# A change to a kernel

A Trainium2 kernel in raw Bass. Each change is traced through the code before it is run; then its result is given, and at the end why.

## The inputs

From the reference program:

~~~python
kernel_name = 'mk_conv_preact_d2_conv_nhwc256_r4_dc814e'
~~~

The reference program's inputs, by name, type and shape:

~~~text
x: float32 [32, 32, 32, 64]
L0_conv_q: float32 [2, 16]
L0_conv_Wk: float32 [64, 32]
L0_conv_Wv: float32 [64, 32]
L0_conv_Wmlp: float32 [32, 4]
L0_conv_alpha: float32 []
L0_conv_We: float32 [4, 3, 3, 64, 64]
L0_conv_be: float32 [4, 64]
L1_conv_t_in_w: float32 [256, 64]
L1_conv_t_conv_w: float32 [128, 4]
L1_conv_t_conv_b: float32 [128]
L1_conv_t_xproj_w: float32 [36, 128]
L1_conv_t_dt_w: float32 [128, 4]
L1_conv_t_dt_b: float32 [128]
L1_conv_t_A_log: float32 [128, 16]
L1_conv_t_D: float32 [128]
L1_conv_t_out_w: float32 [64, 128]
L1_conv_d_in_w: float32 [256, 64]
L1_conv_d_conv_w: float32 [128, 4]
L1_conv_d_conv_b: float32 [128]
L1_conv_d_xproj_w: float32 [36, 128]
L1_conv_d_dt_w: float32 [128, 4]
L1_conv_d_dt_b: float32 [128]
L1_conv_d_A_log: float32 [128, 16]
L1_conv_d_D: float32 [128]
L1_conv_d_out_w: float32 [64, 128]
~~~

## The kernel

This version passes the check below. Parts that the changes do not touch are left out, as marked.

~~~python
from contextlib import ExitStack
import concourse.bass as bass
from concourse import mybir
IMAGES, SIDE, CH = 32, 32, 64
HEADS, DIM_HEAD, EXPERTS, STEPS = 2, 16, 4, 3
PIX = SIDE * SIDE // 2
ROWS2 = SIDE // 2
INNER, STATES, TAPS = 128, 16, 4
SEQS = PIX // SIDE
UNITS = IMAGES * 4
MAIN, ANTI = 3 * 128, 3 * 64
PHASES = 2 * STEPS
def build(nc, x_in, wk, q, wvT, wmlp, alpha, we, be, mamba_w, out, mid_x, mid_n):
    f32, bf16 = mybir.dt.float32, mybir.dt.bfloat16
    ACT, ALU = mybir.ActivationFunctionType, mybir.AluOpType
    X = mybir.AxisListType.X
    ctx = ExitStack()
    def sb(name, shape, dt=f32):
        return ctx.enter_context(nc.sbuf_tensor(name, shape, dt))
    def sem(name):
        return ctx.enter_context(nc.semaphore(name))
    with ctx:
        ident = sb("ident", [128, 128])
# ... lines 24 to 27 left out
        select = sb("select", [128, 2 * STATES, 128], bf16)
# ... lines 29 to 48 left out
        wd = [sb(f"wd{m}", [128, 1]) for m in range(2)]
        wo = [sb(f"wo{m}", [128, CH]) for m in range(2)]
# ... lines 51 to 66 left out
        with ExitStack() as setup_ctx:
            p_setup = [setup_ctx.enter_context(nc.psum_tensor(f"p_setup{i}", [128, 512], f32)) for i in range(4)]
            block = setup_ctx.enter_context(nc.Block())
            @block.sync
            def _(sp):
                for dst, src in loads:
                    sp.dma_start(dst, src).then_inc(weights_loaded, 16)
                sp.wait_ge(weights_loaded, 16 * len(loads))
            @block.gpsimd
            def _(pool):
                def place(ap, fill, base, pattern, count):
                    nc.gpsimd.affine_select(out=ap, in_=ap, compare_op=ALU.not_equal, fill=fill, base=base,
                                            pattern=pattern, channel_multiplier=1).then_inc(const_built, 1)
                    pool.wait_ge(const_built, count)
                pool.wait_ge(const_memset, 5)
                place(ident[:], 1.0, 0, [[-1, 128]], 1)
                place(neg_swap[:, 0:64], -1.0, -64, [[-1, 64]], 2)
                place(neg_swap[:, 64:128], -1.0, 0, [[-1, 64]], 3)
                n = 3
                for off in (0, 1, 64, 65):
                    n += 1
                    place(group_mean[:].rearrange("p (a g k) -> p a g k", a=2, k=2), 0.25, -off,
                          [[0, 2], [-2, 32], [0, 2]], n)
                for off in (0, 64, 96):
                    n += 1
                    place(select[:], 1.0, -off, [[-1, 2 * STATES], [0, 128]], n)
            @block.vector
            def _(dve):
                nc.vector.memset(ident[:], 0.0).then_inc(const_memset, 1)
                nc.vector.memset(neg_swap[:], 0.0).then_inc(const_memset, 1)
                nc.vector.memset(group_mean[:], 0.0).then_inc(const_memset, 1)
                nc.vector.memset(select[:], 0.0).then_inc(const_memset, 1)
                nc.vector.memset(ones[:], 1.0).then_inc(const_memset, 1)
                nc.vector.memset(same_par[:], 0.0).then_inc(dve_chain, 1)
                nc.vector.memset(tie[:], 0.0).then_inc(dve_chain, 1)
                dve.wait_ge(dve_chain, 2)
                nc.vector.memset(same_par[0:64, 0:64], 1.0)
                nc.vector.memset(same_par[64:128, 64:128], 1.0).then_inc(dve_chain, 1)
                for e in range(1, EXPERTS):
                    nc.vector.memset(tie[:, e, 0:e], 1.0).then_inc(dve_chain, 1)
                dve.wait_ge(weights_loaded, 16 * len(loads))
                nc.vector.tensor_tensor(wk_sb[:], wk_sb[:], q_sb[:], ALU.mult).then_inc(dve_chain, 1)
                dve.wait_ge(dve_chain, 7)
                nc.vector.reduce_sum(kq[:], wk_sb[:].rearrange("p (n d) -> p n d", n=HEADS), X).then_inc(dve_chain, 1)
                dve.wait_ge(dve_chain, 8)
                for n in range(HEADS):
                    nc.vector.tensor_scalar(score_w[:, n, :], same_par[:], kq[:, n:n + 1], DIM_HEAD ** -0.5,
                                            ALU.mult, ALU.mult)
                nc.vector.tensor_scalar(gain[:, 2:3], gain[:, 0:1], 0.0, None, ALU.max).then_inc(dve_chain, 1)
                dve.wait_ge(dve_chain, 9)
                dve.wait_ge(gain_act, 3)
                nc.vector.tensor_tensor(gain[:, 3:4], gain[:, 1:2], gain[:, 2:3], ALU.add)
                dve.wait_ge(small_products, 4)
                for n in range(HEADS):
                    nc.vector.tensor_copy(route_w[:, n, :], p_setup[n][:, 0:EXPERTS])
                dve.wait_ge(a_exp, 2)
                for m in range(2):
                    nc.vector.tensor_copy(wdt[m][:], p_setup[2 + m][:, 0:128])
                    nc.vector.tensor_scalar(wa[m][:], wa[m][:], -1.0, None, ALU.mult)
            @block.scalar
            def _(act):
                act.wait_ge(weights_loaded, 16 * len(loads))
                nc.scalar.activation(gain[:, 1:2], gain[:, 0:1], ACT.Abs).then_inc(gain_act, 1)
                act.wait_ge(gain_act, 1)
                nc.scalar.activation(gain[:, 1:2], gain[:, 1:2], ACT.Exp, scale=-1.0).then_inc(gain_act, 1)
                act.wait_ge(gain_act, 2)
                nc.scalar.activation(gain[:, 1:2], gain[:, 1:2], ACT.Ln, bias=1.0).then_inc(gain_act, 1)
                for m in range(2):
                    nc.scalar.activation(wa[m][:], wa[m][:], ACT.Exp).then_inc(a_exp, 1)
            @block.tensor
            def _(pe):
                pe.wait_ge(weights_loaded, 16 * len(loads))
                for n in range(HEADS):
                    nc.tensor.matmul(p_setup[n][:, 0:EXPERTS], wv_sb[:, n, :], wmlp_sb[:, n, :],
                                     start=True, stop=True).then_inc(small_products, 1)
                for m in range(2):
                    nc.tensor.matmul(p_setup[2 + m][:, 0:128], wdt_in[m][:], wdt_out[m][:],
                                     start=True, stop=True).then_inc(small_products, 1)
        stage1(nc, x_in, mid_x, mid_n, dict(
            neg_swap=neg_swap, ones=ones, group_mean=group_mean, tie=tie, score_w=score_w, route_w=route_w,
# ... lines 147 to 149 left out
def stage1(nc, x_in, mid_x, mid_n, c):
    f32 = mybir.dt.float32
    ACT, ALU = mybir.ActivationFunctionType, mybir.AluOpType
    X = mybir.AxisListType.X
    BODIES = IMAGES // 4
    LINKS = 190
    ctx = ExitStack()
    with ctx:
        def sb(name, shape, dt=f32):
            return ctx.enter_context(nc.sbuf_tensor(name, shape, dt))
        def sem(name):
            return ctx.enter_context(nc.semaphore(name))
# ... lines 162 to 183 left out
        parts = sb("parts", [128, 2 * HEADS * EXPERTS + 2 * HEADS])
        NP = 2 * HEADS * EXPERTS
# ... lines 186 to 200 left out
        p_score = [ctx.enter_context(nc.psum_tensor(f"p_score{a}", [128, HEADS, 512], f32)) for a in range(2)]
        p_conv = [ctx.enter_context(nc.psum_tensor(f"p_conv{a}", [128, 512], f32)) for a in range(2)]
        p_small = ctx.enter_context(nc.psum_tensor("p_small", [128, 512], f32))
        P_SWAP, P_SUM, P_MEAN, P_VAR = (slice(0, 4), slice(16, 16 + NP + 4), slice(64, 66), slice(80, 82))
# ... lines 205 to 243 left out
        def _(sp):
            fetched, done = (loaded_x, loaded_y), (stored_x, stored_y)
            def fetch(body, g):
                for a in range(2):
                    sp.dma_start(x0[g][a][:], x_in[4 * body + 2 * g + a]).then_inc(fetched[g], 16)
            def store(body, g):
                sp.wait_ge(x_out, 2 * body + g + 1)
                for a in range(2):
                    sp.dma_start(mid_x[4 * body + 2 * g + a], x1[g][a][:]).then_inc(done[g], 16)
                    sp.dma_start(mid_n[4 * body + 2 * g + a], xn[g][a][:]).then_inc(done[g], 16)
            for g in range(2):
                fetch(0, g)
            with sp.Fori(0, BODIES - 1) as i:
                for g in range(2):
                    store(i, g)
                    sp.wait_ge(done[g], 64 * i + 64)
                    fetch(i + 1, g)
            for g in range(2):
                store(BODIES - 1, g)
                sp.wait_ge(done[g], 64 * BODIES)
        @block.tensor
        def _(pe):
            def group_sums(n):
                pe.wait_ge(gn_mean_in, n + 1)
                nc.tensor.matmul(p_small[:, P_MEAN], c["group_mean"][:], moments[:, :, 0],
                                 start=True, stop=True).then_inc(gn_mean, 1)
                pe.wait_ge(gn_var_in, n + 1)
                nc.tensor.matmul(p_small[:, P_VAR], c["group_mean"][:], gn[:, 2, :],
                                 start=True, stop=True).then_inc(gn_var, 1)
            def score(i, k):
                g, t = k % 2, k // 2
                for a in range(2):
# ... lines 276 to 279 left out
                    for n in range(HEADS):
                        mm = nc.tensor.matmul(p_score[a][:, n, :], c["score_w"][:, n, :], xc[g][a][:],
                                              start=True, stop=True)
                    mm.then_inc(score_done, 1)
            def swap(i, k):
                pe.wait_ge(top_ready, i * PHASES + k + 1)
                nc.tensor.matmul(p_small[:, P_SWAP], c["neg_swap"][:], top[:].rearrange("p a n -> p (a n)"),
                                 start=True, stop=True).then_inc(swap_done, 1)
            def total(i, k):
                pe.wait_ge(parts_ready, i * PHASES + k + 1)
                nc.tensor.matmul(p_small[:, P_SUM], c["ones"][:], parts[:],
                                 start=True, stop=True).then_inc(sum_done, 1)
            def conv(i, k, a):
                g = k % 2
                P = i * PHASES + k
# ... lines 295 to 302 left out
                for w, src in ((w_main, padded), (w_anti, shifted)):
                    for dx in range(3):
                        mm = nc.tensor.matmul(p_conv[a][:], w[g][a][:, dx, :], src[g][a][:, :, dx:dx + SIDE],
                                              start=(n == 0), stop=(n == 5))
                        n += 1
                mm.then_inc(conv_done, 1)
            with pe.Fori(0, BODIES) as i:
                group_sums(4 * i)
# ... lines 311 to 326 left out
        def _(act):
            def group_root(n):
                act.wait_ge(gn_v, n + 1)
                nc.scalar.activation(gn[:, 4, :], gn[:, 3, :], ACT.Ln).then_inc(gn_ln, 1)
                act.wait_ge(gn_ln, n + 1)
                nc.scalar.activation(gn[:, 5, :], gn[:, 4, :], ACT.Exp, scale=-0.5).then_inc(gn_rs, 1)
            def step_out(i, k):
                g = k % 2
                for a in range(2):
                    act.wait_ge(conv_done, (i * PHASES + k) * 2 + a + 1)
                    nc.scalar.activation(xc[g][a][:], p_conv[a][:], ACT.Identity,
                                         bias=bias[g][:, a:a + 1]).then_inc(x_step, 1)
            nc.scalar.preload_act_table_set("natural_log_exp_and_others")
            with act.Fori(0, BODIES) as i:
                group_root(4 * i)
                group_root(4 * i + 1)
                for k in range(PHASES):
                    P = i * PHASES + k
                    act.wait_ge(neg_top_ready, P + 1)
                    for a in range(2):
                        for n in range(HEADS):
                            ex = nc.scalar.activation(attn[a][:, n, :], p_score[a][:, n, :], ACT.Exp,
                                                      bias=neg_top[:, a, n:n + 1],
                                                      accum_out=parts[:, NP + 2 * a + n:NP + 2 * a + n + 1])
                        ex.then_inc(exp_done, 1)
                    act.wait_ge(wexp_in, P + 1)
                    nc.scalar.activation(prob[:], logit[:], ACT.Exp, scale=1.0 / 1.5).then_inc(wexp_done, 1)
                    if 1 <= k <= PHASES - 2:
                        step_out(i, k - 1)
                    act.wait_ge(wsel_ready, P + 1)
                    for a in range(2):
                        act.wait_ge(w_ready, 2 * P + a + 1)
                        nc.scalar.mul(mix0[a][:], c["we"][:, 0, :], wsel[:, a, 0:1])
                        nc.scalar.mul(mix1[a][:], c["we"][:, 1, :], wsel[:, a, 1:2]).then_inc(mix01, 1)
                group_root(4 * i + 2)
                group_root(4 * i + 3)
        @block.gpsimd
        def _(pool):
            for g in range(2):
                for a in range(2):
                    nc.gpsimd.memset(w_anti[g][a][:], 0.0).then_inc(zeroed, 1)
                    nc.gpsimd.memset(shifted[g][a][:], 0.0).then_inc(zeroed, 1)
            pool.wait_ge(zeroed, 8)
            nc.gpsimd.memset(pool_scrap[:], 0.0).then_inc(w_ready, 2)
            nc.gpsimd.memset(pool_scrap2[:], 0.0).then_inc(shifted_ready, 2)
            with pool.Fori(0, BODIES) as i:
                for k in range(PHASES):
                    g, P = k % 2, i * PHASES + k
                    for a in range(2):
                        pool.wait_ge(mix_ready, 2 * P + a + 1)
                        nc.gpsimd.tensor_tensor(w_main[g][a][:].rearrange("p d c -> p (d c)"), mix0[a][:, 0:MAIN],
                                                mix1[a][:, 0:MAIN], ALU.add).then_inc(w_main_done, 1)
                        pool.wait_ge(w_main_done, 2 * P + a + 1)
                        for par in range(2):
                            rows, cols = slice(64 * par, 64 * par + 64), slice(64 - 64 * par, 128 - 64 * par)
                            nc.gpsimd.tensor_tensor(
                                w_anti[g][a][rows, :, cols],
                                mix0[a][rows, MAIN:].rearrange("p (d c) -> p d c", d=3),
                                mix1[a][rows, MAIN:].rearrange("p (d c) -> p d c", d=3),
                                ALU.add).then_inc((w_even_done, w_ready)[par], 1)
                            pool.wait_ge((w_even_done, w_ready)[par], 2 * P + a + 1 + 2 * par)
                    for a in range(2):
                        pool.wait_ge(modul_ready, 2 * P + a + 1)
                        m3 = modul[a][:].rearrange("p (j w) -> p j w", j=ROWS2)
                        x3 = xc[g][a][:].rearrange("p (j w) -> p j w", j=ROWS2)
                        nc.gpsimd.tensor_tensor(shifted[g][a][0:64, 0:ROWS2 - 1, 1:SIDE + 1], m3[0:64, 1:, :],
                                                x3[0:64, 1:, :], ALU.mult).then_inc(shifted_even_done, 1)
                        pool.wait_ge(shifted_even_done, 2 * P + a + 1)
                        nc.gpsimd.tensor_tensor(shifted[g][a][64:128, 1:ROWS2, 1:SIDE + 1], m3[64:128, :ROWS2 - 1, :],
                                                x3[64:128, :ROWS2 - 1, :], ALU.mult).then_inc(shifted_ready, 1)
                        if a == 0 or k < PHASES - 1:
                            pool.wait_ge(shifted_ready, 2 * P + a + 3)
        @block.vector
        def _(dve):
# ... lines 401 to 437 left out
            def phase(i, k):
                g, t = k % 2, k // 2
                P = i * PHASES + k
# ... lines 441 to 458 left out
                for a in range(2):
                    pt = nc.vector.tensor_tensor(
                        parts[:, 8 * a:8 * a + 8].rearrange("p (n e) -> p n e", n=HEADS), c["route_w"][:],
                        pooled[:, 2 * a:2 * a + 2].unsqueeze(2).broadcast_to([128, HEADS, EXPERTS]), ALU.mult)
                pt.then_inc(parts_ready, 1)
                dve.wait_ge(sum_done, P + 1)
                chain(nc.vector.reciprocal(r[:], p_small[:, 16 + NP:16 + NP + 4]))
                nc.vector.tensor_scalar(kmap[:], r[:], float(CH * PIX), c["gain"][:, 3:4], ALU.mult, ALU.mult)
                chain(nc.vector.tensor_tensor(
                    logit_n[:].rearrange("p a n e -> p (a n) e"), p_small[:, 16:16 + NP].rearrange("p (m e) -> p m e", e=4),
                    r[:].unsqueeze(2).broadcast_to([128, 4, EXPERTS]), ALU.mult))
                chain(nc.vector.tensor_tensor(logit[:], logit_n[:, :, 0, :], logit_n[:, :, 1, :], ALU.add))
                chain(nc.vector.scalar_tensor_tensor(logit[:], logit[:], float(CH), allowed[g][:], ALU.mult, ALU.mult))
                chain(nc.vector.tensor_tensor(logit[:], logit[:], penalty[g][:], ALU.add))
                chain(nc.vector.reduce_max(col[:, 0, :], logit[:], X))
                def per_image(j):
                    return col[:, j, :].unsqueeze(2).broadcast_to([128, 2, EXPERTS])
# ... lines 476 to 493 left out
                for a in range(2):
# ... lines 495 to 499 left out
                    dve.wait_ge(modul_ready, 2 * P + a + 1)
                    nc.vector.tensor_tensor(padded[g][a][:, :, 1:SIDE + 1],
                                            modul[a][:].rearrange("p (j w) -> p j w", j=ROWS2),
                                            xc[g][a][:].rearrange("p (j w) -> p j w", j=ROWS2),
# ... lines 504 to 533 left out
def stage2(nc, mid_x, mid_n, out, c):
    f32, bf16 = mybir.dt.float32, mybir.dt.bfloat16
    ACT, ALU = mybir.ActivationFunctionType, mybir.AluOpType
    ident, select, wi, wc, wcb, wbc, wdt, wdtb, wa, wd, wo = (
        c[k] for k in ("ident", "select", "wi", "wc", "wcb", "wbc", "wdt", "wdtb", "wa", "wd", "wo"))
    N = STATES
    HALF = SIDE // 2
    ROWS, COLS = 0, 1
    BODIES = IMAGES - 2
    ctx = ExitStack()
    with ctx:
        def sb(name, shape, dt=f32):
            return ctx.enter_context(nc.sbuf_tensor(name, shape, dt))
        def ps(name):
            return ctx.enter_context(nc.psum_tensor(name, [128, 512], f32))
        def sem(name):
            return ctx.enter_context(nc.semaphore(name))
        norm_in = sb("norm_in", [128, PIX])
        resid = sb("resid", [128, PIX])
        rows_out = sb("rows_out", [128, SIDE, ROWS2])
        cols_in = sb("cols_in", [128, SIDE, ROWS2])
        result = sb("result", [128, ROWS2, SIDE])
        two, four = range(2), range(4)
        xi = sb("xi", [128, SEQS, SIDE])
        gate = [sb(f"gate{b}", [128, PIX]) for b in two]
        xconv = [sb(f"xconv{b}", [128, PIX]) for b in two]
        soft = sb("soft", [128, PIX])
        relu = sb("relu", [128, PIX])
        dt = [sb(f"dt{b}", [128, SEQS, SIDE]) for b in two]
        dtx = [sb(f"dtx{b}", [128, PIX]) for b in two]
        parts = [sb(f"bcparts{b}", [128, PIX], bf16) for b in two]
        rest = sb("rest", [128, PIX])
        drive = [sb(f"drive{b}", [128, PIX]) for b in two]
        state = [sb(f"state{b}", [128, PIX]) for b in four]
        c_sb = [sb(f"c_sb{b}", [128, PIX]) for b in four]
        read = [sb(f"read{b}", [128, PIX]) for b in four]
        y_skip = [sb(f"y_skip{b}", [128, PIX]) for b in two]
        gated = [sb(f"gated{b}", [128, PIX]) for b in two]
        p_a, p_b = ps("p_a"), ps("p_b")
        p_B = [ps("p_B0"), ps("p_B1")]
        p_C = ps("p_C")
        p_decay = [ps("p_decay0"), ps("p_decay1")]
        p_y = ps("p_y")
        norm_loaded = sem("norm_loaded")
        resid_loaded = sem("resid_loaded")
        out_stored = sem("out_stored")
        xz_done = sem("xz_done")
        even_in = sem("even_in")
        xi_copied = sem("xi_copied")
        tap0_done = sem("tap0_done")
        taps_done = sem("taps_done")
        gate_ready = sem("gate_ready")
# ... lines 586 to 592 left out
        part_copied = sem("part_copied")
        rest_ready = sem("rest_ready")
        parts_ready = sem("parts_ready")
        b_done = sem("b_done")
        c_done = sem("c_done")
        c_copied = sem("c_copied")
        decay_done = sem("decay_done")
        drive_done = sem("drive_done")
        scan_done = sem("scan_done")
        read_done = sem("read_done")
        y_added = sem("y_added")
        skip_done = sem("skip_done")
        gated_done = sem("gated_done")
        proj_done = sem("proj_done")
        left = sem("left")
        cols_ready = sem("cols_ready")
        decay_zeroed = sem("decay_zeroed")
        def ge(eng, s, value):
            if not isinstance(value, int) or value > 0:
                eng.wait_ge(s, value)
        def each_unit(eng, slot):
            first = [(ROWS, v % 2, v // 2) for v in range(4)]
            last = [(COLS, v % 2, IMAGES - 2 + v // 2) for v in range(4)]
            def around(i):
                return [(ROWS, 1, i + 1), (COLS, 0, i), (COLS, 1, i), (ROWS, 0, i + 2), (ROWS, 1, i + 2),
                        (COLS, 0, i + 1)]
            for v in range(4):
                slot(v, v % 2, first[v - 1] if v else None, first[v], (first + [(COLS, 0, 0)])[v + 1])
            with eng.Fori(0, BODIES) as i:
                units = around(i)
                for v in range(4):
                    slot(4 + 4 * i + v, v % 2, units[v], units[v + 1], units[v + 2])
            for v in range(4):
                slot(UNITS - 4 + v, v % 2, last[v - 1] if v else (ROWS, 1, IMAGES - 1), last[v],
                     last[v + 1] if v < 3 else None)
        block = ctx.enter_context(nc.Block())
        @block.sync
        def _(sp):
            sp.dma_start(norm_in[:], mid_n[0]).then_inc(norm_loaded, 16)
            sp.dma_start(resid[:], mid_x[0]).then_inc(resid_loaded, 16)
            for n in (1, 2):
                sp.wait_ge(xz_done, 2 * n)
                sp.dma_start(norm_in[:], mid_n[n]).then_inc(norm_loaded, 16)
            with sp.Fori(0, BODIES - 1) as i:
                sp.wait_ge(left, 4 * i + 6)
                sp.dma_start(out[i], result[:].rearrange("p j w -> p (j w)")).then_inc(out_stored, 16)
                sp.wait_ge(xz_done, 4 * i + 8)
                sp.dma_start(norm_in[:], mid_n[i + 3]).then_inc(norm_loaded, 16)
                sp.wait_ge(out_stored, 16 * i + 16)
                sp.dma_start(resid[:], mid_x[i + 1]).then_inc(resid_loaded, 16)
            for n in range(BODIES - 1, IMAGES):
                sp.wait_ge(left, 4 * n + 6 if n < IMAGES - 1 else UNITS)
                sp.dma_start(out[n], result[:].rearrange("p j w -> p (j w)")).then_inc(out_stored, 16)
                sp.wait_ge(out_stored, 16 * (n + 1))
                if n < IMAGES - 1:
                    sp.dma_start(resid[:], mid_x[n + 1]).then_inc(resid_loaded, 16)
        @block.tensor
        def _(pe):
            def project_in(u, unit):
                m, half, image = unit
                if m == ROWS:
                    pe.wait_ge(norm_loaded, 16 * image + 16)
                else:
                    pe.wait_ge(cols_ready, image + 1)
                ge(pe, left, u - 1)
                ge(pe, rest_ready, u)
                x_cols, z_cols = slice(0, INNER), slice(INNER, 2 * INNER)
                if m == ROWS:
                    par = slice(CH * half, CH * half + CH)
                    nc.tensor.matmul(p_a[:], wi[0][par, x_cols], norm_in[par, :], start=True, stop=True)
                    ge(pe, relu_done, u)
                    ge(pe, soft_steps, 3 * u - 2)
                    nc.tensor.matmul(p_b[:], wi[0][par, z_cols], norm_in[par, :],
                                     start=True, stop=True).then_inc(xz_done, 1)
                else:
                    ge(pe, relu_done, u)
                    ge(pe, soft_steps, 3 * u - 2)
                    for p in two:
                        par = slice(CH * p, CH * p + CH)
                        rows_in = cols_in[par, HALF * half:HALF * half + HALF, :]
                        if p:
                            pe.wait_ge(even_in, 2 * image + half + 1)
                        nc.tensor.matmul(p_a[:, 256 * p:256 * p + 256], wi[1][par, x_cols], rows_in,
                                         start=True, stop=True)
                        nc.tensor.matmul(p_b[:, 256 * p:256 * p + 256], wi[1][par, z_cols], rows_in,
                                         start=True, stop=True).then_inc((even_in, xz_done)[p], 1)
            def project_dt_bc(u, b, unit):
                m = unit[0]
                pe.wait_ge(gate_ready, u + 1)
                pe.wait_ge(xconv_ready, u + 1)
                nc.tensor.matmul(p_a[:], wbc[m][:].rearrange("p a n -> p (a n)"), xconv[b][:],
                                 start=True, stop=True).then_inc(bc_done, 1)
                nc.tensor.matmul(p_b[:], wdt[m][:], xconv[b][:], start=True, stop=True).then_inc(dtraw_done, 1)
            def spread(u, b, s):
                if s == 0:
                    pe.wait_ge(parts_ready, u + 1)
                ge(pe, drive_done, N * u + s - 1)
                nc.tensor.matmul(p_B[s % 2][:], select[:, s, :], parts[b][:], start=True, stop=True).then_inc(b_done, 1)
                ge(pe, c_copied, N * u + s)
                nc.tensor.matmul(p_C[:], select[:, N + s, :], parts[b][:], start=True, stop=True).then_inc(c_done, 1)
            def add_state(u, s):
                if s == 0:
                    ge(pe, skip_done, u)
                pe.wait_ge(read_done, N * u + s + 1)
                nc.tensor.matmul(p_y[:], ident[:], read[s % 4][:], start=(s == 0), stop=(s == N - 1)).then_inc(y_added, 1)
            def project_out(u, b, unit, following):
                m, half, _ = unit
                pe.wait_ge(gated_done, u + 1)
                if following:
                    pe.wait_ge(rest_ready, u + 2)
                if m == ROWS:
                    mm = nc.tensor.matmul(p_a[CH * half:CH * half + CH, :], wo[0][:], gated[b][:],
                                          start=True, stop=True)
                else:
                    by_parity = gated[b][:].rearrange("p (n r) -> p n r", r=2)
                    for p in two:
                        mm = nc.tensor.matmul(p_a[CH * p:CH * p + CH, 0:256], wo[1][:], by_parity[:, :, p],
                                              start=True, stop=True)
                mm.then_inc(proj_done, 1)
            def slot(u, b, before, unit, after):
                for s in range(N):
                    spread(u, b, s)
                    if s >= 2:
                        add_state(u, s - 2)
                    elif before:
                        add_state(u - 1, N - 2 + s)
                    if s == 3 and before:
                        project_out(u - 1, 1 - b, before, True)
                    if s == 5 and after:
                        project_in(u + 1, after)
                    if s == 10 and after:
                        project_dt_bc(u + 1, 1 - b, after)
            project_in(0, (ROWS, 0, 0))
            project_dt_bc(0, 0, (ROWS, 0, 0))
            each_unit(pe, slot)
            for s in (N - 2, N - 1):
                add_state(UNITS - 1, s)
            project_out(UNITS - 1, 1, (COLS, 1, IMAGES - 1), False)
        @block.scalar
        def _(act):
            def in_order(bank, m):
                if m == ROWS:
                    return bank[:].rearrange("p (q t) -> p q t", t=SIDE)
                return bank[:].rearrange("p (r w j) -> p w j r", r=2, w=HALF)
            def same_shape(ap, m):
                if m == ROWS:
                    return ap.rearrange("p (q t) -> p q t", t=SIDE)
                return ap.rearrange("p (w j r) -> p w j r", w=HALF, r=2)
            def copy_xi(u, m):
                act.wait_ge(xz_done, u + 1)
                nc.scalar.copy(same_shape(xi[:].rearrange("p q t -> p (q t)"), m), in_order(p_a, m)).then_inc(xi_copied, 1)
                act.wait_ge(xi_copied, u + 1)
                nc.scalar.activation(p_a[:], xi[:].rearrange("p q t -> p (q t)"), ACT.Identity,
                                     bias=wcb[m][:], scale=wc[m][:, TAPS - 1:TAPS]).then_inc(tap0_done, 1)
            def silus(u, b, m):
                ge(act, gated_done, u - 1)
                nc.scalar.activation(same_shape(gate[b][:], m), in_order(p_b, m), ACT.Silu).then_inc(gate_ready, 1)
                act.wait_ge(taps_done, 3 * u + 3)
                ge(act, skip_done, u - 1)
                nc.scalar.activation(xconv[b][:], p_a[:], ACT.Silu).then_inc(xconv_ready, 1)
            def exp_ln_tables():
                nc.scalar.preload_act_table_set("natural_log_exp_and_others")
            def first_part(u, b):
                act.wait_ge(bc_done, u + 1)
                ge(act, c_done, N * (u - 1))
                nc.scalar.copy(parts[b][:], p_a[:]).then_inc(part_copied, 1)
            def softplus_steps(u, m):
                act.wait_ge(dtraw_done, u + 1)
                nc.scalar.activation(soft[:], p_b[:], ACT.Abs, bias=wdtb[m][:]).then_inc(soft_steps, 1)
                act.wait_ge(soft_steps, 3 * u + 1)
                nc.scalar.activation(soft[:], soft[:], ACT.Exp, scale=-1.0).then_inc(soft_steps, 1)
                act.wait_ge(soft_steps, 3 * u + 2)
                nc.scalar.activation(soft[:], soft[:], ACT.Ln, bias=1.0).then_inc(soft_steps, 1)
            def second_part(u, b):
                act.wait_ge(rest_ready, u + 1)
                nc.scalar.copy(parts[b][64:128, :], rest[64:128, :]).then_inc(part_copied, 1)
            def leave_rows(u, unit):
                _, half, image = unit
                rows = slice(CH * half, CH * half + CH)
                act.wait_ge(proj_done, u + 1)
                ge(act, cols_ready, image)
                nc.scalar.copy(rows_out[rows, :, :].rearrange("p w j -> p j w"),
                               p_a[rows, :].rearrange("p (j w) -> p j w", w=SIDE)).then_inc(left, 1)
            def decay(u, b, m, s):
                if s == 0:
                    act.wait_ge(dt_ready, u + 1)
                ge(act, scan_done, N * u + s - 1)
                nc.scalar.activation(p_decay[s % 2][:].rearrange("p (q t) -> p q t", t=SIDE)[:, :, 1:],
                                     dt[b][:, :, 1:], ACT.Exp, scale=wa[m][:, s:s + 1]).then_inc(decay_done, 1)
            def copy_c(u, s):
                act.wait_ge(c_done, N * u + s + 1)
                ge(act, read_done, N * u + s - 3)
                nc.scalar.copy(c_sb[s % 4][:], p_C[:]).then_inc(c_copied, 1)
            def slot(u, b, before, unit, after):
                for s in range(N):
                    decay(u, b, unit[0], s)
                    copy_c(u, s)
                    if s == 4 and before and before[0] == ROWS:
                        leave_rows(u - 1, before)
                    if s == 6 and after:
                        copy_xi(u + 1, after[0])
                    if s == 8 and after:
                        silus(u + 1, 1 - b, after[0])
                        exp_ln_tables()
                    if s == 11 and after:
                        first_part(u + 1, 1 - b)
                        softplus_steps(u + 1, after[0])
                    if s == 12 and after:
                        second_part(u + 1, 1 - b)
            act.wait_ge(decay_zeroed, 2)
            copy_xi(0, ROWS)
            silus(0, 0, ROWS)
            exp_ln_tables()
            first_part(0, 0)
            softplus_steps(0, ROWS)
            second_part(0, 0)
            each_unit(act, slot)
        @block.gpsimd
        def _(pool):
            def read_state(u, s):
                pool.wait_ge(c_copied, N * u + s + 1)
                ge(pool, y_added, N * u + s - 3)
                pool.wait_ge(scan_done, N * u + s + 1)
                nc.gpsimd.tensor_tensor(read[s % 4][:], state[s % 4][:], c_sb[s % 4][:], ALU.mult).then_inc(read_done, 1)
            def apply_gate(u, b):
                ge(pool, proj_done, u - 1)
                pool.wait_ge(gate_ready, u + 1)
                pool.wait_ge(skip_done, u + 1)
                nc.gpsimd.tensor_tensor(gated[b][:], y_skip[b][:], gate[b][:], ALU.mult).then_inc(gated_done, 1)
            def slot(u, b, before, unit, after):
                for s in range(N):
                    read_state(u, s)
                    if s == 1 and before:
                        apply_gate(u - 1, 1 - b)
            each_unit(pool, slot)
            apply_gate(UNITS - 1, 1)
        @block.vector
        def _(dve):
            def earlier_taps(u, m):
                acc = p_a[:].rearrange("p (q t) -> p q t", t=SIDE)
                dve.wait_ge(tap0_done, u + 1)
                for k in range(1, TAPS):
                    nc.vector.scalar_tensor_tensor(acc[:, :, k:], xi[:, :, :SIDE - k], wc[m][:, TAPS - 1 - k:TAPS - k],
                                                   acc[:, :, k:], ALU.mult, ALU.add).then_inc(taps_done, 1)
                    if k < TAPS - 1:
                        dve.wait_ge(taps_done, 3 * u + k)
            def relu_and_rest(u, b, m):
                dve.wait_ge(part_copied, 2 * u + 1)
                nc.vector.tensor_tensor(rest[64:128, :], p_a[64:128, :], parts[b][64:128, :],
                                        ALU.subtract).then_inc(rest_ready, 1)
                dve.wait_ge(dtraw_done, u + 1)
                dve.wait_ge(soft_steps, 3 * u + 1)
                nc.vector.tensor_scalar(relu[:], p_b[:], wdtb[m][:], 0.0, ALU.add, ALU.max).then_inc(relu_done, 1)
            def make_dt(u, b):
                dve.wait_ge(soft_steps, 3 * u + 3)
                dve.wait_ge(relu_done, u + 1)
                ge(dve, decay_done, N * (u - 1))
                nc.vector.tensor_tensor(dt[b][:].rearrange("p q t -> p (q t)"), relu[:], soft[:],
                                        ALU.add).then_inc(dt_ready, 1)
            def third_part_and_dtx(u, b):
                dve.wait_ge(part_copied, 2 * u + 2)
                nc.vector.tensor_tensor(parts[b][96:128, :], rest[96:128, :], parts[b][96:128, :],
                                        ALU.subtract).then_inc(parts_ready, 1)
                dve.wait_ge(dt_ready, u + 1)
                ge(dve, drive_done, N * (u - 1))
                nc.vector.tensor_tensor(dtx[b][:], dt[b][:].rearrange("p q t -> p (q t)"), xconv[b][:],
                                        ALU.mult).then_inc(dtx_ready, 1)
            def make_drive(u, b, s):
                if s == 0:
                    dve.wait_ge(dtx_ready, u + 1)
                dve.wait_ge(b_done, N * u + s + 1)
                ge(dve, scan_done, N * u + s - 1)
                nc.vector.tensor_tensor(drive[s % 2][:], dtx[b][:], p_B[s % 2][:], ALU.mult).then_inc(drive_done, 1)
            def scan(u, s):
                dve.wait_ge(decay_done, N * u + s + 1)
                dve.wait_ge(drive_done, N * u + s + 1)
                ge(dve, read_done, N * u + s - 3)
                nc.vector.tensor_tensor_scan(state[s % 4][:], p_decay[s % 2][:], drive[s % 2][:], 0.0,
                                             ALU.mult, ALU.add).then_inc(scan_done, 1)
            def skip(u, b, m):
                dve.wait_ge(y_added, N * u + N)
                ge(dve, gated_done, u - 1)
                nc.vector.scalar_tensor_tensor(y_skip[b][:], xconv[b][:], wd[m][:], p_y[:],
                                               ALU.mult, ALU.add).then_inc(skip_done, 1)
            def leave_cols(u, unit):
                _, half, image = unit
                dve.wait_ge(proj_done, u + 1)
                dve.wait_ge(resid_loaded, 16 * image + 16)
                cols = slice(HALF * half, HALF * half + HALF)
                nc.vector.tensor_tensor(result[:, :, cols].rearrange("p j w -> p w j"),
                                        p_a[:, 0:256].rearrange("p (w j) -> p w j", w=HALF),
                                        resid[:].rearrange("p (j w) -> p w j", w=SIDE)[:, cols, :],
                                        ALU.add).then_inc(left, 1)
            def hold_rows(image, rows_unit, cols_unit):
                dve.wait_ge(left, rows_unit + 1)
                if cols_unit is not None:
                    dve.wait_ge(xz_done, cols_unit + 1)
                nc.vector.tensor_copy(cols_in[:], rows_out[:]).then_inc(cols_ready, 1)
            def slot(u, b, before, unit, after):
                for s in range(N):
                    make_drive(u, b, s)
                    scan(u, s)
                    if s == 1 and before:
                        skip(u - 1, 1 - b, before[0])
                    if s == 1 and unit[:2] == (COLS, 1) and not (isinstance(u, int) and u == UNITS - 1):
                        hold_rows(unit[2] + 1, u - 2, u)
                    if s == 1 and isinstance(u, int) and u == 3:
                        hold_rows(0, 1, None)
                    if s == 4 and before and before[0] == COLS:
                        leave_cols(u - 1, before)
                    if s == 7 and after:
                        earlier_taps(u + 1, after[0])
                    if s == 11 and after:
                        relu_and_rest(u + 1, 1 - b, after[0])
                    if s == 12 and after:
                        make_dt(u + 1, 1 - b)
                    if s == 13 and after:
                        third_part_and_dtx(u + 1, 1 - b)
            for s in two:
                nc.vector.memset(p_decay[s][:], 0.0).then_inc(decay_zeroed, 1)
            earlier_taps(0, ROWS)
            relu_and_rest(0, 0, ROWS)
            make_dt(0, 0)
            third_part_and_dtx(0, 0)
            each_unit(dve, slot)
            skip(UNITS - 1, 1, COLS)
            leave_cols(UNITS - 1, (COLS, 1, IMAGES - 1))
def kernel(**inputs):
    import numpy as np
    import concourse.bacc as bacc
    from concourse import mybir as mb
    from concourse.bass_utils import run_bass_kernel_spmd as run
    f32 = mb.dt.float32
    nc = bacc.Bacc("TRN2", target_bir_lowering=False, num_devices=1)
    arrays = {}
    def give(name, a):
        a = np.ascontiguousarray(a)
        arrays[name] = a
        return nc.dram_tensor(name, a.shape, f32, kind="ExternalInput").ap()
    def both(a):
        return np.concatenate([a, a], axis=0)
# ... lines 934 to 963 left out
    out = nc.dram_tensor("out_0", (32, 128, 512), f32, kind="ExternalOutput").ap()
    mid_x = nc.dram_tensor("mid_x", (32, 128, 512), f32, kind="Internal").ap()
    mid_n = nc.dram_tensor("mid_n", (32, 128, 512), f32, kind="Internal").ap()
# ... lines 967 to 971 left out
~~~

## The check

Each version is built for the chip and then run in the instruction-level simulator with its race detector on. The run must end, and the outputs must be finite and agree with the reference within bounds. A version can fail by a data race, a semaphore race, a deadlock, NaN or inf, wrong values, a read of memory that it has not written, or a refusal by the build. The simulator fills memory that was never written with NaN and refuses most reads of bytes that still belong to an earlier tile.

## Change 1, to the kernel above

~~~diff
--- before.py
+++ after.py
@@ -540,6 +540,11 @@
     HALF = SIDE // 2
     ROWS, COLS = 0, 1
     BODIES = IMAGES - 2
+    LAG = 3
+    AHEAD = 2
+    AT = dict(skip=3, gate=3, project_out=5, leave_rows=6, leave_cols=6, hold_rows=1,
+              project_in=1, copy_xi=2, taps=3, silus=7, project_dt_bc=9, softplus=10, relu_and_rest=11,
+              second_part=12, make_dt=13, dtx=14)
     ctx = ExitStack()
     with ctx:
         def sb(name, shape, dt=f32):
@@ -563,7 +568,8 @@
         dtx = [sb(f"dtx{b}", [128, PIX]) for b in two]
         parts = [sb(f"bcparts{b}", [128, PIX], bf16) for b in two]
         rest = sb("rest", [128, PIX])
-        drive = [sb(f"drive{b}", [128, PIX]) for b in two]
+        drive = [sb(f"drive{b}", [128, PIX]) for b in four]
+        decays = [sb(f"decays{b}", [128, PIX]) for b in four]
         state = [sb(f"state{b}", [128, PIX]) for b in four]
         c_sb = [sb(f"c_sb{b}", [128, PIX]) for b in four]
         read = [sb(f"read{b}", [128, PIX]) for b in four]
@@ -571,9 +577,8 @@
         gated = [sb(f"gated{b}", [128, PIX]) for b in two]
         p_a, p_b = ps("p_a"), ps("p_b")
         p_B = [ps("p_B0"), ps("p_B1")]
-        p_C = ps("p_C")
-        p_decay = [ps("p_decay0"), ps("p_decay1")]
-        p_y = ps("p_y")
+        p_C = [ps("p_C0"), ps("p_C1")]
+        p_y = [ps("p_y0"), ps("p_y1")]
         norm_loaded = sem("norm_loaded")
         resid_loaded = sem("resid_loaded")
         out_stored = sem("out_stored")
@@ -654,7 +659,6 @@
                     pe.wait_ge(norm_loaded, 16 * image + 16)
                 else:
                     pe.wait_ge(cols_ready, image + 1)
-                ge(pe, left, u - 1)
                 ge(pe, rest_ready, u)
                 x_cols, z_cols = slice(0, INNER), slice(INNER, 2 * INNER)
                 if m == ROWS:
@@ -688,46 +692,44 @@
                     pe.wait_ge(parts_ready, u + 1)
                 ge(pe, drive_done, N * u + s - 1)
                 nc.tensor.matmul(p_B[s % 2][:], select[:, s, :], parts[b][:], start=True, stop=True).then_inc(b_done, 1)
-                ge(pe, c_copied, N * u + s)
-                nc.tensor.matmul(p_C[:], select[:, N + s, :], parts[b][:], start=True, stop=True).then_inc(c_done, 1)
-            def add_state(u, s):
+                ge(pe, c_copied, N * u + s - 1)
+                nc.tensor.matmul(p_C[s % 2][:], select[:, N + s, :], parts[b][:], start=True, stop=True).then_inc(c_done, 1)
+            def add_state(u, b, s):
                 if s == 0:
-                    ge(pe, skip_done, u)
+                    ge(pe, left, u - 1)
                 pe.wait_ge(read_done, N * u + s + 1)
-                nc.tensor.matmul(p_y[:], ident[:], read[s % 4][:], start=(s == 0), stop=(s == N - 1)).then_inc(y_added, 1)
-            def project_out(u, b, unit, following):
+                nc.tensor.matmul(p_y[b][:], ident[:], read[s % 4][:], start=(s == 0), stop=(s == N - 1)).then_inc(y_added, 1)
+            def project_out(u, b, unit):
                 m, half, _ = unit
                 pe.wait_ge(gated_done, u + 1)
-                if following:
-                    pe.wait_ge(rest_ready, u + 2)
                 if m == ROWS:
-                    mm = nc.tensor.matmul(p_a[CH * half:CH * half + CH, :], wo[0][:], gated[b][:],
+                    mm = nc.tensor.matmul(p_y[b][CH * half:CH * half + CH, :], wo[0][:], gated[b][:],
                                           start=True, stop=True)
                 else:
                     by_parity = gated[b][:].rearrange("p (n r) -> p n r", r=2)
                     for p in two:
-                        mm = nc.tensor.matmul(p_a[CH * p:CH * p + CH, 0:256], wo[1][:], by_parity[:, :, p],
+                        mm = nc.tensor.matmul(p_y[b][CH * p:CH * p + CH, 0:256], wo[1][:], by_parity[:, :, p],
                                               start=True, stop=True)
                 mm.then_inc(proj_done, 1)
             def slot(u, b, before, unit, after):
                 for s in range(N):
                     spread(u, b, s)
-                    if s >= 2:
-                        add_state(u, s - 2)
+                    if s >= LAG:
+                        add_state(u, b, s - LAG)
                     elif before:
-                        add_state(u - 1, N - 2 + s)
-                    if s == 3 and before:
-                        project_out(u - 1, 1 - b, before, True)
-                    if s == 5 and after:
+                        add_state(u - 1, 1 - b, N - LAG + s)
+                    if s == AT["project_out"] and before:
+                        project_out(u - 1, 1 - b, before)
+                    if s == AT["project_in"] and after:
                         project_in(u + 1, after)
-                    if s == 10 and after:
+                    if s == AT["project_dt_bc"] and after:
                         project_dt_bc(u + 1, 1 - b, after)
             project_in(0, (ROWS, 0, 0))
             project_dt_bc(0, 0, (ROWS, 0, 0))
             each_unit(pe, slot)
-            for s in (N - 2, N - 1):
-                add_state(UNITS - 1, s)
-            project_out(UNITS - 1, 1, (COLS, 1, IMAGES - 1), False)
+            for s in range(N - LAG, N):
+                add_state(UNITS - 1, 1, s)
+            project_out(UNITS - 1, 1, (COLS, 1, IMAGES - 1))
         @block.scalar
         def _(act):
             def in_order(bank, m):
@@ -766,46 +768,51 @@
             def second_part(u, b):
                 act.wait_ge(rest_ready, u + 1)
                 nc.scalar.copy(parts[b][64:128, :], rest[64:128, :]).then_inc(part_copied, 1)
-            def leave_rows(u, unit):
+            def leave_rows(u, b, unit):
                 _, half, image = unit
                 rows = slice(CH * half, CH * half + CH)
                 act.wait_ge(proj_done, u + 1)
                 ge(act, cols_ready, image)
                 nc.scalar.copy(rows_out[rows, :, :].rearrange("p w j -> p j w"),
-                               p_a[rows, :].rearrange("p (j w) -> p j w", w=SIDE)).then_inc(left, 1)
+                               p_y[b][rows, :].rearrange("p (j w) -> p j w", w=SIDE)).then_inc(left, 1)
             def decay(u, b, m, s):
                 if s == 0:
                     act.wait_ge(dt_ready, u + 1)
-                ge(act, scan_done, N * u + s - 1)
-                nc.scalar.activation(p_decay[s % 2][:].rearrange("p (q t) -> p q t", t=SIDE)[:, :, 1:],
+                ge(act, scan_done, N * u + s - 3)
+                nc.scalar.activation(decays[s % 4][:].rearrange("p (q t) -> p q t", t=SIDE)[:, :, 1:],
                                      dt[b][:, :, 1:], ACT.Exp, scale=wa[m][:, s:s + 1]).then_inc(decay_done, 1)
             def copy_c(u, s):
                 act.wait_ge(c_done, N * u + s + 1)
                 ge(act, read_done, N * u + s - 3)
-                nc.scalar.copy(c_sb[s % 4][:], p_C[:]).then_inc(c_copied, 1)
+                nc.scalar.copy(c_sb[s % 4][:], p_C[s % 2][:]).then_inc(c_copied, 1)
             def slot(u, b, before, unit, after):
                 for s in range(N):
-                    decay(u, b, unit[0], s)
+                    if s + AHEAD < N:
+                        decay(u, b, unit[0], s + AHEAD)
+                    elif after:
+                        decay(u + 1, 1 - b, after[0], s + AHEAD - N)
                     copy_c(u, s)
-                    if s == 4 and before and before[0] == ROWS:
-                        leave_rows(u - 1, before)
-                    if s == 6 and after:
+                    if s == AT["leave_rows"] and before and before[0] == ROWS:
+                        leave_rows(u - 1, 1 - b, before)
+                    if s == AT["copy_xi"] and after:
                         copy_xi(u + 1, after[0])
-                    if s == 8 and after:
+                    if s == AT["silus"] and after:
                         silus(u + 1, 1 - b, after[0])
                         exp_ln_tables()
-                    if s == 11 and after:
+                    if s == AT["softplus"] and after:
                         first_part(u + 1, 1 - b)
                         softplus_steps(u + 1, after[0])
-                    if s == 12 and after:
+                    if s == AT["second_part"] and after:
                         second_part(u + 1, 1 - b)
-            act.wait_ge(decay_zeroed, 2)
+            act.wait_ge(decay_zeroed, 4)
             copy_xi(0, ROWS)
             silus(0, 0, ROWS)
             exp_ln_tables()
             first_part(0, 0)
             softplus_steps(0, ROWS)
             second_part(0, 0)
+            for s in range(AHEAD):
+                decay(0, 0, ROWS, s)
             each_unit(act, slot)
         @block.gpsimd
         def _(pool):
@@ -822,7 +829,7 @@
             def slot(u, b, before, unit, after):
                 for s in range(N):
                     read_state(u, s)
-                    if s == 1 and before:
+                    if s == AT["gate"] and before:
                         apply_gate(u - 1, 1 - b)
             each_unit(pool, slot)
             apply_gate(UNITS - 1, 1)
@@ -861,26 +868,26 @@
                 if s == 0:
                     dve.wait_ge(dtx_ready, u + 1)
                 dve.wait_ge(b_done, N * u + s + 1)
-                ge(dve, scan_done, N * u + s - 1)
-                nc.vector.tensor_tensor(drive[s % 2][:], dtx[b][:], p_B[s % 2][:], ALU.mult).then_inc(drive_done, 1)
+                ge(dve, scan_done, N * u + s - 3)
+                nc.vector.tensor_tensor(drive[s % 4][:], dtx[b][:], p_B[s % 2][:], ALU.mult).then_inc(drive_done, 1)
             def scan(u, s):
                 dve.wait_ge(decay_done, N * u + s + 1)
                 dve.wait_ge(drive_done, N * u + s + 1)
                 ge(dve, read_done, N * u + s - 3)
-                nc.vector.tensor_tensor_scan(state[s % 4][:], p_decay[s % 2][:], drive[s % 2][:], 0.0,
+                nc.vector.tensor_tensor_scan(state[s % 4][:], decays[s % 4][:], drive[s % 4][:], 0.0,
                                              ALU.mult, ALU.add).then_inc(scan_done, 1)
             def skip(u, b, m):
                 dve.wait_ge(y_added, N * u + N)
                 ge(dve, gated_done, u - 1)
-                nc.vector.scalar_tensor_tensor(y_skip[b][:], xconv[b][:], wd[m][:], p_y[:],
+                nc.vector.scalar_tensor_tensor(y_skip[b][:], xconv[b][:], wd[m][:], p_y[b][:],
                                                ALU.mult, ALU.add).then_inc(skip_done, 1)
-            def leave_cols(u, unit):
+            def leave_cols(u, b, unit):
                 _, half, image = unit
                 dve.wait_ge(proj_done, u + 1)
                 dve.wait_ge(resid_loaded, 16 * image + 16)
                 cols = slice(HALF * half, HALF * half + HALF)
                 nc.vector.tensor_tensor(result[:, :, cols].rearrange("p j w -> p w j"),
-                                        p_a[:, 0:256].rearrange("p (w j) -> p w j", w=HALF),
+                                        p_y[b][:, 0:256].rearrange("p (w j) -> p w j", w=HALF),
                                         resid[:].rearrange("p (j w) -> p w j", w=SIDE)[:, cols, :],
                                         ALU.add).then_inc(left, 1)
             def hold_rows(image, rows_unit, cols_unit):
@@ -890,33 +897,37 @@
                 nc.vector.tensor_copy(cols_in[:], rows_out[:]).then_inc(cols_ready, 1)
             def slot(u, b, before, unit, after):
                 for s in range(N):
-                    make_drive(u, b, s)
+                    if s + 1 < N:
+                        make_drive(u, b, s + 1)
+                    elif after:
+                        make_drive(u + 1, 1 - b, 0)
                     scan(u, s)
-                    if s == 1 and before:
+                    if s == AT["skip"] and before:
                         skip(u - 1, 1 - b, before[0])
-                    if s == 1 and unit[:2] == (COLS, 1) and not (isinstance(u, int) and u == UNITS - 1):
+                    if s == AT["hold_rows"] and unit[:2] == (COLS, 1) and not (isinstance(u, int) and u == UNITS - 1):
                         hold_rows(unit[2] + 1, u - 2, u)
-                    if s == 1 and isinstance(u, int) and u == 3:
+                    if s == AT["hold_rows"] and isinstance(u, int) and u == 3:
                         hold_rows(0, 1, None)
-                    if s == 4 and before and before[0] == COLS:
-                        leave_cols(u - 1, before)
-                    if s == 7 and after:
+                    if s == AT["leave_cols"] and before and before[0] == COLS:
+                        leave_cols(u - 1, 1 - b, before)
+                    if s == AT["taps"] and after:
                         earlier_taps(u + 1, after[0])
-                    if s == 11 and after:
+                    if s == AT["relu_and_rest"] and after:
                         relu_and_rest(u + 1, 1 - b, after[0])
-                    if s == 12 and after:
+                    if s == AT["make_dt"] and after:
                         make_dt(u + 1, 1 - b)
-                    if s == 13 and after:
+                    if s == AT["dtx"] and after:
                         third_part_and_dtx(u + 1, 1 - b)
-            for s in two:
-                nc.vector.memset(p_decay[s][:], 0.0).then_inc(decay_zeroed, 1)
+            for s in four:
+                nc.vector.memset(decays[s][:], 0.0).then_inc(decay_zeroed, 1)
             earlier_taps(0, ROWS)
             relu_and_rest(0, 0, ROWS)
             make_dt(0, 0)
             third_part_and_dtx(0, 0)
+            make_drive(0, 0, 0)
             each_unit(dve, slot)
             skip(UNITS - 1, 1, COLS)
-            leave_cols(UNITS - 1, (COLS, 1, IMAGES - 1))
+            leave_cols(UNITS - 1, 1, (COLS, 1, IMAGES - 1))
 def kernel(**inputs):
     import numpy as np
     import concourse.bacc as bacc
~~~

### Trace

1. Hunks in order.
- The constants LAG=3, AHEAD=2 and the table AT are added. AT moves project_in from s=5 to s=1, copy_xi from 6 to 2, taps from 7 to 3, skip from 1 to 3 and project_out from 3 to 5; hold_rows stays at 1.
- `drive` goes from two tiles to four, and four SBUF tiles `decays` replace the PSUM banks p_decay.
- p_C and p_y become two banks each.
- project_in loses `ge(pe, left, u - 1)`.
- spread waits c_copied at `N * u + s - 1`.
- add_state takes b, and at s=0 waits left instead of skip_done.
- project_out writes p_y[b] and loses its rest_ready wait.
- ScalarE: leave_rows reads p_y[b]; decay writes decays[s % 4] and runs two steps ahead; copy_c alternates banks.
- GpSimd: the gate moves to s=3.
- VectorE: make_drive runs one step ahead of scan; scan, skip and leave_cols use the new names; four memsets fill `decays`.

2. Space. PSUM in stage2 is p_a, p_b, p_B×2, p_C×2 and p_y×2, eight banks of 2 KiB, which is the whole 16 KiB per partition. SBUF grows by six tiles of 2 KiB. The stage2 tiles come to 84 KiB: forty-one of 2 KiB and the two bf16 `parts` of 1 KiB. That is far below 208 KiB, though the outer buffers are partly unseen. `decays` and `drive` are f32 SBUF operands of ScalarE and VectorE, which is legal.

3. Are the zeros in `decays` column 0 written before use? `memset(decays[s][:], 0.0).then_inc(decay_zeroed, 1)` runs four times, and `act.wait_ge(decay_zeroed, 4)` stands before any decay. ScalarE writes only columns 1 onward, so the zeros last.

4. Ring reuse. drive[s%4] is rewritten after `scan_done >= N*u+s-3`, so step s-4 has been scanned. The decays wait is the same. p_B[s%2] is rewritten after drive_done N*u+s-1, which covers step s-2. p_C[s%2] waits c_copied N*u+s-1, which likewise covers step s-2. With u=0, s=4: scan_done ≥ 1, step 0 done. These close.

5. Is p_a free at the earlier project_in? project_in(u+1) keeps `ge(pe, rest_ready, u)`, called with u+1, so it needs rest_ready ≥ u+1. The subtraction for unit u, the last reader of p_a, has finished, and it waited for first_part through part_copied. The output projection no longer uses p_a, so dropping left there is consistent. For p_b, relu_done ≥ u+1 and soft_steps ≥ 3u+1 cover both readers.

6. Is p_y[b] free? add_state(u,b,0) waits left ≥ u-1, so units 0 to u-2 have left, and u-2 is the previous owner of that bank. project_out(u) writes the bank after gated_done, which follows skip's read. `left` is raised by both ScalarE and VectorE: project_out(u+1) comes at s=5 of slot u+2, after add_state(u+2,0) at s=3 has waited left ≥ u+1. Unit u's increment therefore precedes unit u+1's. The last two units are both COLS, on VectorE alone. No mix-up of increments remains.

7. First trips across engines, slot 0. VectorE has already done make_drive(0,0,0), which needs b_done ≥ 1; TensorE's spread(0,0,0) gives it. VectorE at s=0 does make_drive(0,0,1), needing b_done ≥ 2, from TensorE's s=1. TensorE at s=1 goes from spread to project_in(1), ROWS: norm_loaded 16 (image 0), rest_ready ≥ 1, relu_done ≥ 1, soft_steps ≥ 1, all met by the prologue. So TensorE continues to s=2. In general VectorE's iteration s needs TensorE's spread of iteration s+1.

8. Question: does TensorE, at s=1, ever wait for something VectorE emits at its own s=1? Slot 3 has unit (ROWS,1,1), and `(first + [(COLS, 0, 0)])[v + 1]` gives after = (COLS,0,0). TensorE at s=1 calls project_in(4, (COLS,0,0)), which takes the else branch: `pe.wait_ge(cols_ready, image + 1)`, so cols_ready ≥ 1.

9. The first cols_ready increment is in `hold_rows(0, 1, None)`, issued by VectorE where `s == AT["hold_rows"] and isinstance(u, int) and u == 3`, so slot 3, s=1. No earlier slot has unit (COLS,1), so no other increment comes first.

10. VectorE's order in slot 3, s=1 is `make_drive(u, b, s + 1)`, then scan(3,1), then hold_rows. make_drive(3,1,2) waits `b_done >= N * u + s + 1` = 48+2+1 = 51.

11. b_done comes only from spread, once per step. When TensorE stands in project_in(4) at slot 3, s=1, it has issued 48 spreads for units 0 to 2 plus spread(3,·,0) and spread(3,·,1): 50. The 51st is spread(3,·,2), behind the blocked wait in TensorE's own stream. A blocked wait holds the TensorE stream: the Trainium skill's page on TensorE lets only weight loads be pulled ahead of in-flight matmuls, with matmuls in program order, so the s=2 matmul cannot pass.

12. Can another engine break the cycle? cols_ready is raised only by VectorE in hold_rows, and b_done only by TensorE. VectorE waits b_done ≥ 51 with 50 present; TensorE waits cols_ready ≥ 1 with 0 present. Before the change VectorE at s=1 ran make_drive for s=1, needing 50, and project_in stood at s=5, so hold_rows came through. Running make_drive one step ahead and moving project_in to s=1 together close the loop.

13. Later slots, briefly. cols_ready = 2 comes from slot 5 and is needed by project_in(8) in slot 7, so the loop body has room. In slot 4, project_in(5), (COLS,1,0), needs only cols_ready ≥ 1. The cycle lies in slot 3 alone, outside the Fori, and on every schedule.

14. Forecast: no race or illegal operand showed up in the printed lines before slot 3, while the cycle between TensorE's cols_ready wait and VectorE's b_done wait is certain. The run should stop there, with ScalarE, GpSimd and the store queue starved after it. A deadlock is expected.

Verdict before the run: it deadlocks (chance of passing: 2 in 100).

### Result

The version deadlocked.

~~~text
DeadlockException: Deadlock detected!
simulate(): machine quiescent with 6 timeline(s) still parked — deadlock:
  Core 0: DVE waits for PE, PE waits for DVE.
  The program has branches, so an instruction said to be still to come may never run.
  Core 0: DVE is stuck at I-6623 (EventSemaphore, just before kernel.py:872): b_done (Sem165) is 50 and must be >= 51. PE I-2557 (Matmult, kernel.py:694) would add 1, but comes 6 instructions after I-2549, where PE is stuck; 141 more instructions would add to it.
  Core 0: PE is stuck at I-2549 (EventSemaphore, just before kernel.py:679): cols_ready (Sem177) is 0 and must be >= 1. DVE I-6630 (TensorCopy, kernel.py:897) would add 1, but comes 4 instructions after I-6623, where DVE is stuck; 2 more instructions would add to it.
  Core 0: PL is stuck at I-5404 (TensorTensor, kernel.py:823): scan_done (Sem170) is 49 and must be >= 50. DVE I-6628 (TensorScalarPtr, kernel.py:877) would add 1, but comes 3 instructions after I-6623, where DVE is stuck; 142 more instructions would add to it.
  Core 0: SP is stuck at I-8159 (FusedRegOps, just before kernel.py:643): left (Sem176) is 2 and must be >= 6. ACT I-4115 (TensorCopy, kernel.py:776) would add 1, but comes 17 instructions after I-4087, where ACT is stuck; 9 more instructions would add to it.
  Core 0: ACT is stuck at I-4087 (EventSemaphore, just before kernel.py:787): c_done (Sem166) is 50 and must be >= 51. PE I-2559 (Matmult, kernel.py:696) would add 1, but comes 7 instructions after I-2549, where PE is stuck; 141 more instructions would add to it.
~~~

## Trying a fix

Steps 10 to 12 found this: DVE wants b_done 51 with 50, PE wants cols_ready 1 with 0. Slot 125 repeats it, since `project_in(126)` needs the copy held there. Moving `project_in` to s=2 issues the needed spread first and mends both; `copy_xi` can stay at 2.

~~~diff
--- before.py
+++ after.py
@@ -544,5 +544,5 @@
     AHEAD = 2
     AT = dict(skip=3, gate=3, project_out=5, leave_rows=6, leave_cols=6, hold_rows=1,
-              project_in=1, copy_xi=2, taps=3, silus=7, project_dt_bc=9, softplus=10, relu_and_rest=11,
+               project_in=2, copy_xi=2, taps=3, silus=7, project_dt_bc=9, softplus=10, relu_and_rest=11,
               second_part=12, make_dt=13, dtx=14)
     ctx = ExitStack()
~~~

In slots 3 and 125 TensorE issues the spread for s=2 before it waits for cols_ready, so VectorE's make_drive passes and hold_rows follows. ScalarE's copy_xi at s=2 then needs only that same TensorE iteration, which asks for nothing later from ScalarE. Waits guarding the banks are unchanged and no space is added. A hidden race past slot 3 is the remaining risk; the printed rings and left counts close, so a pass is likely. Chance of passing: 90 in 100.

The patched version passed the check.

The run confirms that the one-line patch ends the deadlock and that the rest of the schedule passes in the simulator; the patched version was not run on a chip. The patch cures the fault by reordering TensorE's own stream. It gives up one step of the lead: `project_in` now moves from s=5 to s=2, not to 1. By the printed waits, calling `hold_rows` ahead of `make_drive` in its iteration is another place to mend.

## Why change 1 failed

The rule comes from the code: each stream runs in order, so neither increment can precede the wait in front of it. Before the change, the step that VectorE multiplied at its s=1 used a spread already issued, and TensorE met the `cols_ready` wait four steps later. A chip would hang too; the Trainium skill's page on debugging hangs lists an unsatisfiable set of semaphore waits as a cause.

The trace in hindsight. Steps 8 to 11 decided it, and they hold.

Step 13 is false where it says "The cycle lies in slot 3 alone". Slot 125 has unit (COLS,1,30) and is followed by (COLS,0,31). There `project_in(126)` needs `cols_ready` 32, and 31 are present: one from slot 3 and 30 from the loop. VectorE stands before its `hold_rows` at `b_done` 125*16+3 = 2003, with 2002 issued. The failing run stopped in slot 3 and never reached it.

Recounts of the SBUF sum (41 tiles of 2 KiB plus two of 1 KiB, 84 KiB), of slot 5 giving `cols_ready` 2, and of unit 8 as the first to need it agree with the code.

Step 2 left the outer buffers open, since part of them is not printed; the build reaching the simulator settles the space. The patched version settles the ring and p_y reuse of steps 4 to 6 for the simulator only; on a chip they are not run.

To carry over. When a change moves a wait, or a step with its wait, earlier in any engine's stream, recount, for every slot that the move touches, what each stream must issue before the increment that another is waiting for. Include the slots unrolled before and after the loop.
